# A change to a kernel

A Trainium2 kernel in raw Bass. Each change is traced through the code before it is run; then its result is given, and at the end why.

## The inputs

From the reference program:

~~~python
kernel_name = 'mk_flamingo_gated_d2_seqx_r8_9b69f9'
~~~

The reference program's inputs, by name, type and shape:

~~~text
x: float32 [32, 64, 128]
ctx_1024: float32 [32, 64, 128]
g_xattn: float32 [2]
g_ffn: float32 [2]
L0_xattn_Wq: float32 [128, 128]
L0_xattn_bq: float32 [128]
L0_xattn_Wk: float32 [128, 128]
L0_xattn_bk: float32 [128]
L0_xattn_Wv: float32 [128, 128]
L0_xattn_bv: float32 [128]
L0_xattn_Wo: float32 [128, 128]
L0_xattn_bo: float32 [128]
L0_ffn_Wr: float32 [128, 8]
L0_ffn_W1: float32 [8, 128, 512]
L0_ffn_b1: float32 [8, 512]
L0_ffn_W2: float32 [8, 512, 128]
L0_ffn_b2: float32 [8, 128]
L1_xattn_Wq: float32 [128, 128]
L1_xattn_bq: float32 [128]
L1_xattn_Wk: float32 [128, 128]
L1_xattn_bk: float32 [128]
L1_xattn_Wv: float32 [128, 128]
L1_xattn_bv: float32 [128]
L1_xattn_Wo: float32 [128, 128]
L1_xattn_bo: float32 [128]
L1_ffn_w_gate: float32 [352, 128]
L1_ffn_w_up: float32 [352, 128]
L1_ffn_w_down: float32 [128, 352]
~~~

## The kernel

This version passes the check below. Parts that the changes do not touch are left out, as marked.

~~~python
from contextlib import ExitStack
import numpy as np
import concourse.bass as bass
from concourse import mybir
F32 = mybir.dt.float32
I32 = mybir.dt.int32
ALU = mybir.AluOpType
ACT = mybir.ActivationFunctionType
AX = mybir.AxisListType.X
P = 128
B, S, D = 32, 64, 128
TILES = B * S // P
H, HD = 16, 8
E, FF, TOPK = 8, 512, 2
FC = FF // P
MLP = 352
MT = 3
BLK = 16
FINE = 2.0 ** 22
EPS = 1e-5
G4 = TILES // 4
PAIRS = TILES // 2
RPT = 2
MOE_TILES = (B * TOPK + E * (RPT - 1)) // RPT
SLOTS = RPT * MOE_TILES
NCOL = max(B, MOE_TILES)
NONE = B
WEXP = FF + FC * D + FC
DFT = 32
SPARE = RPT
ROWS = B + SPARE
RADIX = 64
FAR = 3.0e38
RPC = 4
CODES = SLOTS // RPC
CODE_MAX = RADIX ** RPC - 1
CTX_BANK = (4, 6, 7, 4)
TOP4 = 4
_COLS = [
# ... lines 40 to 46 left out
COL = {}
# ... lines 48 to 51 left out
NPAR = _n
NPAR_K, NPAR_A = COL["cos"][0], COL["wo0"][0]
class Steps:
    def __init__(self, eng, sem):
        self.eng, self.sem, self.base, self.n = eng, sem, 0, 0
    def at(self, base):
        self.base, self.n = base, 0
    def did(self, ins):
        ins.then_inc(self.sem, 1)
        self.n += 1
        return ins
    def mark(self, ins):
        self.did(ins)
        return self.base + self.n
    def after(self, count):
        self.eng.wait_ge(self.sem, count)
    def settle(self):
        self.eng.wait_ge(self.sem, self.base + self.n)
    def step(self, ins):
        self.did(ins)
        self.settle()
def build(nc, a):
    with ExitStack() as ctx:
        def sb(name, cols, dt=F32):
            return ctx.enter_context(nc.sbuf_tensor("s_" + name, [P] + list(cols), dt))
# ... lines 77 to 85 left out
        ps = ctx.enter_context(nc.psum_tensor("ps", [P, 8, 512], F32))
        def shaped(v, shape):
            if len(shape) == 1:
                return v
            names = "abcdef"[:len(shape)]
            return v.rearrange(f"p ({' '.join(names)}) -> p {' '.join(names)}", **dict(zip(names, shape)))
        def carve(start, *shape):
            return shaped(region[:, start:start + int(np.prod(shape))], shape)
        taken = [0]
        def sm(*shape):
            lo = taken[0]
            taken[0] += int(np.prod(shape))
            return shaped(small[:, lo:taken[0]], shape)
        def pc(name, parts=P):
            lo, hi = COL[name]
            return par[0:parts, lo:hi]
        def tile(v, t):
            return v[:, t, :] if isinstance(t, int) else v[:, bass.ds(t, 1), :].rearrange("p a d -> p (a d)")
# ... lines 104 to 124 left out
        NW = 2 * MT * P + MLP
        NB_W = NW // BLK
        wnat, wv, wm, wd_ = (carve(19712 + NW * i, NW) for i in range(4))
        wguT, wdT = carve(24320, 2 * MT * P), carve(25088, MT, D)
        xf, qf = carve(10240, TILES * P), carve(12288, B, 2, DFT)
        pp, pq = carve(14336, B, 2, DFT), carve(16384, B, 2, DFT)
# ... lines 131 to 140 left out
        hm, hd = ([carve(k + 2 * MLP * i, 2 * MLP) for i in range(2)] for k in range(12 * MLP, 20 * MLP, 4 * MLP))
        hT = [carve(7040 + 2 * MT * P * i, 2, MT, P) for i in range(2)]
        stats, mv, ve, rstd = sm(TILES, 6), sm(TILES, 2), sm(TILES), sm(TILES)
        negmean, shift, spare = sm(TILES), sm(TILES), sm(1)
# ... lines 145 to 157 left out
        NH = MLP // BLK
        hsc, hin = ([sm(2 * NH) for _ in range(3)] for _ in range(2))
        hmx = [sm(2 * NH, 2)[:, :, 0] for _ in range(3)]
        assert taken[0] <= 2136, taken[0]
        names = """ld_wk ld_par ld_x0 ld_x1 ld_ctx0 ld_ctx1 ld_ctx2 q_raw q_turned ld_rest ld_ctxn ld_wall ld_ffn kbd_first kbd_second kbd_done spare_zero vbd_zero vbd_half hmask_ready bias_rows bias_product bias_ready x_biased gates preloaded
# ... lines 163 to 170 left out
        y1_done y1_ready o_done x3_done
        xn_d xv_done xm_done xd_done xq_done xqt_done xqt_used gate_done gu_done sg_done hh_done hv_done hm_done hd_done hq_done ht_done ht_used dn_done x4_done out_done dve_d""".split()
        m = {n: ctx.enter_context(nc.semaphore(n)) for n in names}
        x_sem = [m["ld_x0"], m["ld_x1"]]
# ... lines 175 to 195 left out
        def powers(pool, g0, g1):
            ln["pool"] += 1
            pool.wait_ge(m["ve_ready"], 2 * ln["pool"])
            pool.tensor_tensor(rstd[:, g0:g1], ve[:, g0:g1], pc("half")[:, g0:g1], ALU.pow).then_inc(m["pow_done"], 1)
            pool.wait_ge(m["pow_done"], ln["pool"])
            pool.tensor_tensor(shift[:, g0:g1], negmean[:, g0:g1], rstd[:, g0:g1], ALU.mult).then_inc(m["rstd_ready"], 1)
        def blocks(z):
            return z.rearrange("p (n k) -> p n k", k=BLK)
        def spread(z, nblk):
            return z.unsqueeze(2).broadcast_to([P, nblk, BLK])
        def fp4_scale(eng, st, src, nblk, amax, sc, inv, v):
            st.step(eng.tensor_reduce(amax, blocks(src), AX, ALU.max, apply_absolute_value=True))
            st.step(eng.tensor_scalar(sc, amax, FINE / 6.0, FINE * 1e-12, ALU.mult, ALU.max))
            st.step(eng.reciprocal(inv, sc))
            return fp4_shrunk(eng, blocks(v), blocks(src), spread(inv, nblk))
        def fp4_shrunk(eng, out, src, inv):
            return eng.scalar_tensor_tensor(out, src, 1.0 - 2.0 ** -24, inv, ALU.mult, ALU.mult)
        def fp4_off(eng, out, mag, z):
            return eng.scalar_tensor_tensor(out, mag, 1.5, z, ALU.max, ALU.subtract)
        def fp4_round(eng, st, v, mag, diff):
            st.step(fp4_off(eng, diff, mag, v))
            return fp4_off(eng, diff, mag, diff)
        def fp4_unscale(eng, diff, sc, nblk, out):
            return eng.tensor_tensor(blocks(out), blocks(diff), spread(sc, nblk), ALU.mult)
        @block.sync
        def _(sp):
            xs = a["x"].rearrange("(t u) s d -> (u s) t d", u=2)
            sp.dma_start(par[:, 0:NPAR_K], a["par"][:, 0:NPAR_K]).then_inc(m["ld_wk"], 16)
            sp.dma_start(ctxS[:, 0:8 * S], a["ctxT"][:, 0:8 * S]).then_inc(m["ld_ctx0"], 16)
            sp.dma_start(par[:, NPAR_K:NPAR_A], a["par"][:, NPAR_K:NPAR_A]).then_inc(m["ld_par"], 16)
            sp.dma_start(ctxS[:, 8 * S:16 * S], a["ctxT"][:, 8 * S:16 * S]).then_inc(m["ld_ctx1"], 16)
            sp.dma_start(x[:, 0:TILES // 2, :], xs[:, 0:TILES // 2, :]).then_inc(m["ld_x0"], 16)
            sp.dma_start(ctxS[:, 16 * S:B * S], a["ctxT"][:, 16 * S:B * S]).then_inc(m["ld_ctx2"], 16)
            sp.dma_start(x[:, TILES // 2:TILES, :], xs[:, TILES // 2:TILES, :]).then_inc(m["ld_x1"], 16)
            sp.dma_start(par[:, NPAR_A:NPAR], a["par"][:, NPAR_A:NPAR]).then_inc(m["ld_rest"], 16)
            sp.dma_start(ctxN[:], a["ctx"].rearrange("(t u) s d -> (u s) t d", u=2)).then_inc(m["ld_ctxn"], 16)
            for e in range(E):
                sp.dma_start(wall[:, e, :], a["wall"][e]).then_inc(m["ld_wall"], 16)
            sp.wait_ge(m["x1_done"], TILES)
            sp.dma_start(wnat, a["ffn"]).then_inc(m["ld_ffn"], 16)
            sp.wait_ge(m["ld_wall"], 16 * E)
            sp.wait_ge(m["experts_ready"], 1)
            def feed(j):
                e = sp.value_load(experts[0:1, j:j + 1], min_val=0, max_val=E - 1)
                if j >= 6:
                    sp.wait_ge(m["y2_done"], j - 5)
                sp.dma_start(wbuf[j % 6], wall[:, bass.ds(e, 1), :].rearrange("p a w -> p (a w)")).then_inc(w_sem[j % 6], 16)
            for j in range(MOE_TILES):
                feed(j)
            out = a["out"].rearrange("(q t u) s d -> q (u s) t d", t=2, u=2)
            for q in range(PAIRS):
                sp.wait_ge(m["x4_done"], q + 1)
                sp.dma_start(out[q], x[:, 2 * q:2 * q + 2, :]).then_inc(m["out_done"], 16)
            sp.wait_ge(m["out_done"], 16 * PAIRS)
        @block.gpsimd
        def _(pool):
# ... lines 252 to 258 left out
            def bias_rows():
                pool.wait_ge(m["ld_rest"], 16)
                pool.tensor_copy(bvrep, pc("bv_col")[:, H:H + 1].broadcast_to([P, P])).then_inc(m["bias_rows"], 1)
                pool.tensor_copy(borow, pc("ident")[:, H:H + 1].broadcast_to([P, P])).then_inc(m["bias_rows"], 1)
            def head_blocks(g):
                pool.wait_ge(m["rope_sum"], g + 1)
                pool.wait_ge(m["s_done"], 4 * (g - 1))
                cols = kT[:, 8 * g:8 * g + 8, :].rearrange("p b s -> p (b s)")
                for j in range(8):
                    pool.tensor_scalar(kbd[g % 2][:, j, :], cols, hmask[:, j:j + 1], None, ALU.mult).then_inc(m["kbd_done"], 1)
# ... lines 269 to 277 left out
            def bias_added(g):
                pool.wait_ge(m["xn_a_late" if g >= 2 else "xn_a"], 4 * (g % 2) + 4)
                pool.wait_ge(m["bias_ready"], 1)
                pool.tensor_tensor(x[:, 4 * g:4 * g + 4, :], x[:, 4 * g:4 * g + 4, :],
                                   bout.unsqueeze(1).broadcast_to([P, 4, D]), ALU.add).then_inc(m["x_biased"], 1)
            def late_queries(g):
                for j, table in enumerate(("cos", "sin")):
                    pool.wait_ge(m["q_raw"], 2 * (g - 2) + j + 1)
                    pool.tensor_tensor(qraw[g - 2][j], qraw[g - 2][j], pc(table).unsqueeze(1).broadcast_to([P, 8, S]),
                                       ALU.mult).then_inc(m["q_turned"], 1)
                pool.wait_ge(m["q_turned"], 2 * (g - 1))
                pool.tensor_tensor(qT[:, 8 * g:8 * g + 8, :], qraw[g - 2][0], qraw[g - 2][1], ALU.add).then_inc(m["rope_sum"], 1)
# ... lines 290 to 302 left out
            pool.wait_ge(m["packed_ready"], 1)
            def gather(first, last):
                for i in range(first, last):
                    code = pool.value_load(packed[0:1, i:i + 1], min_val=0, max_val=CODE_MAX)
                    rows = [((code // RADIX ** k) % RADIX).with_bounds(min_val=0, max_val=ROWS - 1) for k in range(RPC)]
# ... lines 308 to 314 left out
            pool.wait_ge(m["wsc_ready"], 1)
            pool.tensor_tensor(blocks(wv), blocks(wnat), spread(win, NB_W), ALU.mult).then_inc(m["wv_ready"], 1)
            gather(6, 7)
            pool.wait_ge(m["wabs_ready"], 1)
            pool.tensor_tensor(blocks(wm), blocks(wm), spread(win, NB_W), ALU.mult).then_inc(m["wm_ready"], 1)
            gather(7, 8)
            pool.wait_ge(m["wm_ready"], 1)
            pool.tensor_scalar(wm, wm, FINE, 1.5, ALU.mult, ALU.max).then_inc(m["wm_ready"], 1)
            gather(8, 10)
            pool.wait_ge(m["wv_ready"], 1)
# ... lines 325 to 336 left out
            def values_added(q):
                pool.wait_ge(m["of_done"], 2 * q + 2)
                pool.tensor_tensor(of1[:, 2 * q:2 * q + 2, :], of1[:, 2 * q:2 * q + 2, :], of2[:, 2 * q:2 * q + 2, :],
                                   ALU.add).then_inc(m["of_ready"], 1)
            def x_unscale(g):
                pool.wait_ge(m["xd_done"], g + 1)
                fp4_unscale(pool, qd[g % 2], xsc[g % 2], 4 * D // BLK, qv[g % 2]).then_inc(m["xq_done"], 1)
            for q in range(PAIRS):
                values_added(q)
            powers(pool, 0, 4)
# ... lines 347 to 350 left out
            x_unscale(1)
            for q in range(1, PAIRS + 1):
                u = (q - 1) % 2
                pool.wait_ge(m["hd_done"], q)
                if q >= 3:
                    pool.wait_ge(m["ht_done"], q - 2)
                fp4_unscale(pool, hd[u], hsc[(q - 1) % 3], 2 * NH, hq[u].rearrange("p a n -> p (a n)")).then_inc(m["hq_done"], 1)
                if q in (2, 4):
                    x_unscale(q // 2 + 1)
        @block.scalar
        def _(act):
            def preload(function):
                act.activation(spare, pc("gate")[:, 0:1], function).then_inc(m["preloaded"], 1)
                preloads.append(function)
                act.wait_ge(m["preloaded"], len(preloads))
# ... lines 366 to 368 left out
            def values_kept(r):
                act.wait_ge(m["v_done"], r + 1)
                for half in range(2):
                    rows = slice(S * half, S * half + S)
                    src = ps[rows, 4 + r % 2, :].rearrange("p (b c h d) -> p b c h d", b=4, c=8, h=2)[:, :, :, half, :]
                    lo = (HD + 1) * half
                    act.copy(vbd[rows, 4 * r:4 * r + 4, :, lo:lo + HD], src).then_inc(m["v_used"], 1)
            def x_transposed(g):
                act.wait_ge(m["tr1"], g + 1)
                act.copy(xt[:, 512 * g:512 * g + 512], ps[:, 6 + g % 2, :]).then_inc(m["tr1_used"], 1)
            act.wait_ge(m["vbd_zero"], 2)
            act.wait_ge(m["vbd_half"], 2)
# ... lines 381 to 384 left out
            x_transposed(1)
            def key_blocks(g, first, last):
                act.wait_ge(m["hmask_ready"], 2)
                act.wait_ge(m["rope_sum"], g + 1)
                cols = kT[:, 8 * g:8 * g + 8, :].rearrange("p b s -> p (b s)")
                for j in range(first, last):
                    act.activation(kbd[g][:, j, :], cols, ACT.Identity, scale=hmask[:, j:j + 1]).then_inc(m["kbd_second" if g else "kbd_first"], 1)
            def late_projection(g):
                act.wait_ge(m["proj"], G4 + g + 1)
                col = COL["bias0"][0]
                for j in range(2):
                    act.activation(qraw[g - 2][j].rearrange("p b s -> p (b s)"), ps[:, 2 * g + j, :], ACT.Identity,
                                   bias=par[:, col + j:col + j + 1]).then_inc(m["q_raw"], 1)
# ... lines 398 to 405 left out
            def exponent(t):
                act.wait_ge(m["s_sub"], t + 1)
                act.activation(pr[t % 2], ssub[t % 2].rearrange("p h s -> p (h s)"), ACT.Exp, scale=scale).then_inc(m["exp_done"], 1)
            def probs_turned(t):
                for half in range(2):
                    act.wait_ge(m["tp_done"], 2 * t + (half + 1))
                    act.copy(pT[t % 2][:, 4 * half:4 * half + 4, :].rearrange("p a c -> p (a c)"),
                             ps[:, 4 + half, :]).then_inc(m["pt_done"], 1)
            def output_turned(t):
                act.wait_ge(m["at_done"], t + 1)
                act.copy(anT[t % 2], ps[:, 6 + t % 2, 2 * P:3 * P]).then_inc(m["at_copied"], 1)
            def context_turned(g):
                act.wait_ge(m["cf_done"], g + 1)
                act.copy(ctxF[:, 512 * g:512 * g + 512], ps[:, CTX_BANK[g], :]).then_inc(m["cf_used"], 1)
            def tokens_turned(g):
                act.wait_ge(m["tr2"], g + 1)
                act.copy(xt[:, 512 * g:512 * g + 512], ps[:, g, :]).then_inc(m["tr2_used"], 1)
            def kv_turned(n):
                act.wait_ge(m["kv_done"], n + 1)
                z, bank = (kf, 6 + n % 2) if n < G4 else (vf, 2 + n % 2)
                act.copy(z[:, 8 * (n % G4):8 * (n % G4) + 8].rearrange("p b c s -> p (b c s)"), ps[:, bank, :]).then_inc(m["kv_used"], 1)
            late_projection(2)
            exponent(0)
# ... lines 429 to 456 left out
            def gelu(j):
                act.wait_ge(m["h_done"], j + 1)
                for c in range(FC):
                    ins = act.activation(hg[j % 3][:, c, :], ps[:, j % 3, RPT * S * c:RPT * S * (c + 1)], ACT.Gelu,
                                         bias=wbuf[j % 6][:, FF + FC * D + c:FF + FC * D + c + 1])
                ins.then_inc(m["hg_done"], 1)
# ... lines 463 to 468 left out
            def weights_turned(g):
                act.wait_ge(m["wq_tr"], g + 1)
                dst = wdT.rearrange("p c d -> p (c d)") if g == 2 else wguT[:, MT * P * g:MT * P * (g + 1)]
                src = ps[:, 2 + g % 2, 0:MT * P]
                ins = act.activation(dst, src, ACT.Identity, scale=tg[:, 3:4]) if g == 2 else act.copy(dst, src)
                ins.then_inc(m["wq_used"], 1)
            def x_turned(g):
                act.wait_ge(m["xf_done"], g + 1)
                act.copy(xf[:, 512 * g:512 * g + 512], ps[:, 2 * (g % 2), :]).then_inc(m["xf_used"], 1)
            def sums_read(k):
                act.wait_ge(m["hs_done"], k + 1)
                if k:
                    act.wait_ge(m["hs_turned"], k)
                act.copy(cfs.rearrange("p k c -> p (k c)"), ps[:, 4 + k, :]).then_inc(m["hs_read"], 1)
            def sums_turned(k):
                act.wait_ge(m["hs_turned"], k + 1)
                if k:
                    act.wait_ge(m["corr_done"], k)
                act.copy(cfT.rearrange("p n c -> p (n c)"), ps[:, 6, 0:2 * P]).then_inc(m["cf_ready"], 1)
            def exp_lead(k):
                act.wait_ge(m["lead_ready"], k + 1)
                act.activation(ec, lead, ACT.Exp).then_inc(m["lead_exp"], 1)
            def turn_gx(k):
                act.wait_ge(m["lags_turned"], k + 1)
                if k:
                    act.wait_ge(m["g_done"], 4 * k)
                act.copy(gx, ps[:, 4 + 2 * k, 0:P].rearrange("p (t h) -> p t h", h=H).unsqueeze(3).broadcast_to([P, TILES // 2, H, HD])
                         ).then_inc(m["gx_ready"], 1)
            def y1_turned(g):
                act.wait_ge(m["y1_done"], g + 1)
                act.copy(y1.rearrange("p a b -> p (a b)"), ps[:, 4, :]).then_inc(m["y1_ready"], 1)
            kv_turned(2)
            kv_turned(3)
# ... lines 502 to 506 left out
            sums_turned(0)
            kv_turned(4)
            exp_lead(0)
            sums_read(1)
            sums_turned(1)
            turn_gx(0)
            kv_turned(5)
            exp_lead(1)
            kv_turned(6)
            turn_gx(1)
            kv_turned(7)
            preload(ACT.Silu)
            weights_turned(0)
            weights_turned(1)
            y1_turned(0)
            weights_turned(2)
            y1_turned(1)
            def turned_x(g):
                act.wait_ge(m["xqt_done"], g + 1)
                if g >= 2:
                    act.wait_ge(m["gu_done"], 2 * (g - 1))
                act.copy(xqT[g % 2], ps[:, 0, :]).then_inc(m["xqt_used"], 1)
            def silu(q):
                act.wait_ge(m["gate_done"], q + 1)
                act.activation(sg[q % 2], ps[:, 1:3, 0:MLP], ACT.Silu).then_inc(m["sg_done"], 1)
            def magnitude(q):
                act.wait_ge(m["hv_done"], q + 1)
                if q >= 2:
                    act.wait_ge(m["hd_done"], q - 1)
                act.activation(hm[q % 2], hh[q % 2].rearrange("p a n -> p (a n)"), ACT.Abs, scale=FINE).then_inc(m["hm_done"], 1)
            def x_magnitude(g):
                act.wait_ge(m["xv_done"], g + 1)
                if g >= 2:
                    act.wait_ge(m["xd_done"], g - 1)
                act.activation(qm[g % 2], qv[g % 2], ACT.Abs, scale=FINE).then_inc(m["xm_done"], 1)
            normalise(act, 0, 4, m["xn_d"], 11)
            y1_turned(2)
            normalise(act, 4, 8, m["xn_d"], 12)
            x_magnitude(0)
            y1_turned(3)
            turned_x(0)
            normalise(act, 8, 12, m["xn_d"], 13)
            silu(0)
            x_magnitude(1)
            normalise(act, 12, 16, m["xn_d"], 14)
            def finish(q):
                act.wait_ge(m["dn_done"], q + 1)
                act.copy(x[:, 2 * q:2 * q + 2, :].rearrange("p t d -> p (t d)"), ps[:, 7, 0:2 * D]).then_inc(m["x4_done"], 1)
            for q in range(PAIRS + 2):
                if q + 1 < PAIRS:
                    silu(q + 1)
                if q < PAIRS:
                    magnitude(q)
                if q in (1, 3):
                    x_magnitude((q + 3) // 2)
                if q >= 2:
                    finish(q - 2)
                if 1 <= q <= PAIRS:
                    act.wait_ge(m["ht_done"], q)
                    act.copy(hT[(q - 1) % 2].rearrange("p a k b -> p a (k b)"), ps[:, 5:7, 0:MT * P]).then_inc(m["ht_used"], 1)
                if q in (0, 2, 4):
                    turned_x(q // 2 + 1)
        @block.vector
        def _(dve):
            st = Steps(dve, m["dve_a"])
            dve.memset(vbd[0:S, :, :, HD + 1:2 * HD + 2], 0.0).then_inc(m["vbd_zero"], 1)
            dve.memset(vbd[0:S, :, :, HD:HD + 1], 1.0).then_inc(m["vbd_zero"], 1)
            dve.wait_ge(m["ld_par"], 16)
            dve.tensor_reduce(hsum, pc("ident").rearrange("p (h d) -> p h d", d=HD), AX, ALU.add).then_inc(m["hmask_ready"], 1)
            dve.wait_ge(m["hmask_ready"], 1)
            dve.tensor_tensor(hmask, hsum[:, 0:8], hsum[:, 8:H], ALU.add).then_inc(m["hmask_ready"], 1)
            for r in range(G4 + 2):
                if r in (1, 2):
                    dve.wait_ge(x_sem[r - 1], 16)
                    ln_stats(dve, st, 8 * (r - 1), 8 * r)
                col = COL["bias0"][0] + (2 if r < G4 else 0)
                dve.wait_ge(m["proj"], r + 1)
                if r >= 2:
                    dve.wait_ge(m["rope_sum"], r - 1)
                for j, table in enumerate(("cos", "sin")):
                    dve.scalar_tensor_tensor(
                        rt[r % 2][j], ps[:, 2 * (r % 2) + j, :].rearrange("p (b s) -> p b s", s=S), par[:, col + j:col + j + 1],
                        pc(table).unsqueeze(1).broadcast_to([P, 8, S]), ALU.add, ALU.mult).then_inc(m["rope_half"], 1)
                if r == 2:
                    dve.wait_ge(m["rope_sum"], 1)
                    dve.wait_ge(m["hmask_ready"], 2)
                    for j in range(4):
                        dve.tensor_scalar(kbd[0][:, j, :], kT[:, 0:8, :].rearrange("p b s -> p (b s)"), hmask[:, j:j + 1], None,
                                          ALU.mult).then_inc(m["kbd_first"], 1)
                if r == 3:
                    normalise(dve, TILES // 2, TILES, m["xn_a_late"], 2)
            def scores(u):
                return ps[:, 2 * u:2 * u + 2, :].rearrange("p a (h k) -> p (a h) k", k=S)
            def values_out(u):
                return ps[:, 6 + u, 0:H * (HD + 1)].rearrange("p (h d) -> p h d", d=HD + 1)
            def row_max(t):
                dve.wait_ge(m["s_done"], t + 1)
                dve.tensor_reduce(mx[t % 2], scores(t % 2), AX, ALU.max).then_inc(m["mx_done"], 1)
            def subtract(t):
                dve.wait_ge(m["mx_done"], t + 1)
                if t >= 2:
                    dve.wait_ge(m["exp_done"], t - 1)
                else:
                    dve.wait_ge(m["rope_sum"], G4 + 1 + t)
                dve.tensor_tensor(ssub[t % 2], scores(t % 2), mx[t % 2].unsqueeze(2).broadcast_to([P, H, S]),
                                  ALU.subtract).then_inc(m["s_sub"], 1)
            def inverse_sums(t):
                dve.wait_ge(m["pv_done"], t + 1)
                dve.reciprocal(rl[t % 2], values_out(t % 2)[:, :, HD]).then_inc(m["rl_done"], 1)
            def divide(t):
                dve.wait_ge(m["rl_done"], t + 1)
                dve.tensor_tensor(an[t % 2].rearrange("p (h d) -> p h d", d=HD), values_out(t % 2)[:, :, 0:HD],
                                  rl[t % 2].unsqueeze(2).broadcast_to([P, H, HD]), ALU.mult).then_inc(m["an_done"], 1)
            def add_out(t):
                dve.wait_ge(m["y_done"], t + 1)
                dve.wait_ge(m["x_biased"], t // 4 + 1)
                dve.scalar_tensor_tensor(x[:, t, :], ps[:, 6 + t % 2, 3 * P:4 * P], tg[:, 0:1], x[:, t, :],
                                         ALU.mult, ALU.add).then_inc(m["x1_done"], 1)
# ... lines 625 to 651 left out
            def pool_group(g):
                dve.wait_ge(m["tr2_used"], g + 1)
                dve.tensor_reduce(pooled[:, 8 * g:8 * g + 8], xt[:, 512 * g:512 * g + 512].rearrange("p (b s) -> p b s", s=S),
                                  AX, ALU.add).then_inc(m["pooled_ready"], 1)
            pool_group(0)
            normalise(dve, TILES - 1, TILES, m["xn_b_late"], 6)
# ... lines 658 to 660 left out
            dve.wait_ge(m["route_mm"], 1)
            sr.step(dve.tensor_scalar(lg[0:B], ps[0:B, 1, 0:E], 1.0 / S, None, ALU.mult))
            sr.step(dve.max(lmax[0:B], lg[0:B]))
            sr.step(dve.max_index(lidx[0:B], lmax[0:B], lg[0:B]))
            sr.step(dve.tensor_copy(lidf[0:B], lidx[0:B, 0:2]))
            for k in range(2):
                sr.did(dve.tensor_scalar(oh[0:B, k, :], pc("iota_e", B), lidf[0:B, k:k + 1], None, ALU.is_equal))
# ... lines 668 to 671 left out
            sr.did(dve.tensor_copy(rank[0:B], ps[0:B, 2, 0:E]))
            sr.step(dve.tensor_scalar(tcol[0:E], ps[0:E, 1, 0:NCOL], 1.0 / RPT, (RPT - 1) / (2.0 * RPT), ALU.mult, ALU.add))
            dve.tensor_scalar(tcol[0:E], tcol[0:E], 1.5 * 2 ** 23, 1.5 * 2 ** 23, ALU.add, ALU.subtract).then_inc(m["route_in"], 1)
            dve.wait_ge(m["le_ready"], 1)
            sr.step(dve.tensor_scalar(ls[0:B], le[0:B], 1.0, None, ALU.add))
            sr.step(dve.reciprocal(lw[0:B, 0:1], ls[0:B]))
            dve.wait_ge(m["route_mm"], 3)
            dve.tensor_tensor(tend[0:E], ps[0:E, 2, P:P + MOE_TILES], pc("iota_j", E), ALU.is_le).then_inc(m["route_in"], 1)
            sr.step(dve.scalar_tensor_tensor(base2[0:B], ps[0:B, 0, 0:E], float(RPT), rank[0:B], ALU.mult, ALU.add))
            for k in range(2):
                sr.did(dve.tensor_tensor(slot_t[0:B, k, :], oh[0:B, k, :], base2[0:B], ALU.mult))
            sr.settle()
            sr.step(dve.tensor_reduce(slot_k[0:B], slot_t[0:B], AX, ALU.add))
            dve.wait_ge(m["route_mm"], 4)
            dve.tensor_scalar(experts[0:1], ps[0:1, 3, 0:MOE_TILES], float(E - 1), None, ALU.min).then_inc(m["experts_ready"], 1)
# ... lines 687 to 689 left out
            dve.tensor_tensor(ohb[0:B], ohs[0:B, 0, :], ohs[0:B, 1, :], ALU.add).then_inc(m["route_in"], 1)
            sr.step(dve.tensor_tensor(lw[0:B, 1:2], le[0:B], lw[0:B, 0:1], ALU.mult))
            dve.wait_ge(m["route_mm"], 5)
            sr.step(dve.scalar_tensor_tensor(pk[0:1], ps[0:1, 0, 0:SLOTS], 0.0, pc("spare", 1), ALU.is_equal, ALU.mult))
            sr.step(dve.scalar_tensor_tensor(pk[0:1], ps[0:1, 0, 0:SLOTS], float(NONE), pk[0:1], ALU.add, ALU.add))
            slot = pk[0:1].rearrange("p (j k) -> p j k", k=RPC)
            high = slot[:, :, RPC - 1]
            for k in reversed(range(RPC - 1)):
                sr.step(dve.scalar_tensor_tensor(pk1[0:1], high, float(RADIX), slot[:, :, k], ALU.mult, ALU.add))
                high = pk1[0:1]
            dve.tensor_copy(packed[0:1], pk1[0:1]).then_inc(m["packed_ready"], 1)
            sr.did(dve.tensor_scalar(wt[0:B], oh[0:B, 0, :], lw[0:B, 0:1], None, ALU.mult))
            sr.step(dve.tensor_scalar(ohw[0:B], ohs[0:B, 0, :], lw[0:B, 0:1], None, ALU.mult))
            dve.scalar_tensor_tensor(wt[0:B], oh[0:B, 1, :], lw[0:B, 1:2], wt[0:B], ALU.mult, ALU.add).then_inc(m["wt_ready"], 1)
            dve.scalar_tensor_tensor(ohw[0:B], ohs[0:B, 1, :], lw[0:B, 1:2], ohw[0:B], ALU.mult, ALU.add).then_inc(m["wt_ready"], 1)
# ... lines 705 to 714 left out
            def rows_of(i):
                code = dve.value_load(packed[0:1, i:i + 1], min_val=0, max_val=CODE_MAX)
                return [((code // RADIX ** k) % RADIX).with_bounds(min_val=0, max_val=ROWS - 1) for k in range(RPC)]
# ... lines 718 to 726 left out
            for i in range(CODES):
# ... lines 728 to 731 left out
                if i == 1:
                    dve.wait_ge(m["ld_ffn"], 16)
                    sr.did(dve.tensor_reduce(wmx, blocks(wnat), AX, ALU.max, apply_absolute_value=True))
                if i == 2:
                    sr.settle()
                    sr.step(dve.tensor_scalar(wsc, wmx, FINE / 6.0, FINE * 1e-12, ALU.mult, ALU.max))
                    sr.did(dve.reciprocal(win, wsc))
                if i == 3:
# ... lines 740 to 743 left out
            def group(z, g):
                return z[:, 4 * g:4 * g + 4, :].rearrange("p t d -> p (t d)")
            def moe_out(g):
                dve.wait_ge(m["x2_tr"], g + 1)
                dve.scalar_tensor_tensor(group(x, g), ps[:, 4 + g % 2, :], tg[:, 1:2], group(x, g),
                                         ALU.mult, ALU.add).then_inc(m["x2_done"], 1)
                dve.wait_ge(m["x2_done"], g + 1)
                ln_stats(dve, dc, 4 * g, 4 * g + 4)
            def products(g):
                rows = slice(8 * g, 8 * g + 8)
                dve.wait_ge(m["q_done"], g + 1)
                dve.wait_ge(m["kv_used"], g + 1)
                qps = ps[:, 2 * (g % 2) + 1, :].rearrange("p (b c s) -> p b c s", c=2, s=DFT)
                for z, k in ((pp, kf[:, rows]), (pq, kf[:, rows, ::-1, :])):
                    dve.tensor_tensor(z[:, rows], qps, k, ALU.mult).then_inc(m["pp_done"], 1)
            def best_lags(k):
# ... lines 760 to 762 left out
                for b in range(2):
                    dc.did(dve.max(v8[:, b, :], corr[:, b, :]))
                dc.settle()
                dve.tensor_tensor(lead, corr, v8[:, :, 0:1].broadcast_to([P, 2, S]), ALU.subtract).then_inc(m["lead_ready"], 1)
                dc.step(dve.memset(v8[:, :, TOP4:8], FAR))
                for b in range(2):
                    dc.did(dve.match_replace(rest[:, b, :], v8[:, b, :], corr[:, b, :], -FAR))
                dc.settle()
                dve.wait_ge(m["lead_exp"], k + 1)
                dc.step(dve.scalar_tensor_tensor(sel, rest, -0.5 * FAR, ec, ALU.is_le, ALU.mult))
                dc.step(dve.tensor_reduce(s4, sel, AX, ALU.add))
                dc.step(dve.reciprocal(s4, s4))
                if k:
                    dve.wait_ge(m["lags_turned"], k)
                dve.tensor_tensor(gw, sel, s4.unsqueeze(2).broadcast_to([P, 2, S]), ALU.mult).then_inc(m["lags_ready"], 1)
            def roll_values(q):
                dve.wait_ge(m["kv_used"], G4 + q // 2 + 1)
                dve.wait_ge(m["g_done"], q + 1)
                rows = slice(4 * q, 4 * q + 4)
                for z, (o, v) in enumerate(((of1, vf[:, rows]), (of2, vf[:, rows, ::-1, :]))):
                    gps = ps[:, q % 2, :].rearrange("p (t z u c s) -> p z t u c s", t=2, z=2, u=2, c=2)[:, z]
                    dve.tensor_tensor(o[:, 2 * q:2 * q + 2, :], gps, v, ALU.mult).then_inc(m["of_done"], 1)
            def bias_added(g):
                dve.wait_ge(m["bo_scaled"], 1)
                dve.wait_ge(*((m["xn_c_late"], 4) if g == 3 else (m["xn_c"], 4 * g + 4)))
                dve.tensor_tensor(x[:, 4 * g:4 * g + 4, :], x[:, 4 * g:4 * g + 4, :],
                                  bo1g.unsqueeze(1).broadcast_to([P, 4, D]), ALU.add).then_inc(m["bo_added"], 1)
            for g in range(G4):
                moe_out(g)
            dve.tensor_scalar(bo1g, pc("bo1"), tg[:, 2:3], None, ALU.mult).then_inc(m["bo_scaled"], 1)
            products(0)
            bias_added(0)
            products(1)
            bias_added(1)
            products(2)
            bias_added(2)
            bias_added(3)
            products(3)
            best_lags(0)
            best_lags(1)
            for q in range(PAIRS):
                roll_values(q)
            dd = Steps(dve, m["dve_d"])
            def attention_out(g):
                dve.wait_ge(m["bo_added"], g + 1)
                dve.wait_ge(m["o_done"], g + 1)
                dve.scalar_tensor_tensor(group(x, g), ps[:, 5, :], tg[:, 2:3], group(x, g), ALU.mult, ALU.add).then_inc(m["x3_done"], 1)
            def x_stats(g):
                dve.wait_ge(m["x3_done"], g + 1)
                ln_stats(dve, dd, 4 * g, 4 * g + 4)
            def x_scale(g):
                u = g % 2
                dve.wait_ge(m["xn_d"], 4 * g + 4)
                if g >= 2:
                    dve.wait_ge(m["xqt_done"], g - 1)
                fp4_scale(dve, dd, xn[:, 4 * g:4 * g + 4, :].rearrange("p t d -> p (t d)"), 4 * D // BLK,
                          xmx[u], xsc[u], xin[u], qv[u]).then_inc(m["xv_done"], 1)
            def x_round(g):
                dve.wait_ge(m["xm_done"], g + 1)
                fp4_round(dve, dd, qv[g % 2], qm[g % 2], qd[g % 2]).then_inc(m["xd_done"], 1)
            def pair_step(q):
                u, w, n3 = q % 2, (q - 1) % 2, q % 3
                first, second = q < PAIRS, 1 <= q <= PAIRS
                if first:
                    dve.wait_ge(m["sg_done"], q + 1)
                    dve.wait_ge(m["gu_done"], q + 1)
                    dve.tensor_tensor(hh[u], sg[u], ps[:, 3:5, 0:MLP], ALU.mult).then_inc(m["hh_done"], 1)
                if first:
                    if q >= 3:
                        dve.wait_ge(m["hq_done"], q - 2)
                    dve.wait_ge(m["hh_done"], q + 1)
                    flat = hh[u].rearrange("p a n -> p (a n)")
                    dd.step(dve.tensor_reduce(hmx[n3], blocks(flat), AX, ALU.max, apply_absolute_value=True))
                    dd.step(dve.tensor_scalar(hsc[n3], hmx[n3], FINE / 6.0, FINE * 1e-12, ALU.mult, ALU.max))
                    dd.step(dve.reciprocal(hin[n3], hsc[n3]))
                if second:
                    dve.wait_ge(m["hm_done"], q)
                    dd.step(fp4_off(dve, hd[w], hm[w], hh[w].rearrange("p a n -> p (a n)")))
                    fp4_off(dve, hd[w], hm[w], hd[w]).then_inc(m["hd_done"], 1)
                if first:
                    fp4_shrunk(dve, blocks(flat), blocks(flat), spread(hin[n3], 2 * NH)).then_inc(m["hv_done"], 1)
            def out_and_stats(g):
                attention_out(g)
                x_stats(g)
            out_and_stats(0)
            out_and_stats(1)
            x_scale(0)
            x_round(0)
            out_and_stats(2)
            out_and_stats(3)
            x_scale(1)
            for q in range(PAIRS + 1):
                pair_step(q)
                if q in (0, 2, 4):
                    x_round(q // 2 + 1)
                if q in (1, 3):
                    x_scale((q + 3) // 2)
        @block.tensor
        def _(pe):
            mm, tr = pe.matmul, pe.transpose
            ident = pc("ident")
            def project(r):
                src = ctxT if r < G4 else shaped(xt[:, 0:B * S], (B, S))
                cols = src[:, 8 * (r % G4):8 * (r % G4) + 8, :].rearrange("p b s -> p (b s)")
                if r >= 2:
                    pe.wait_ge(m["rope_half"], 2 * (r - 1))
                w = ("wk0", "wk0r") if r < G4 else ("wq0", "wq0r")
                mm(ps[:, 2 * (r % 2), :], pc(w[0]), cols, start=True, stop=True)
                mm(ps[:, 2 * (r % 2) + 1, :], pc(w[1]), cols, start=True, stop=True).then_inc(m["proj"], 1)
            def values(r):
                if r >= 2:
                    pe.wait_ge(m["v_used"], 2 * (r - 1))
                for k in range(4):
                    for half in range(2):
                        ins = mm(ps[S * half:S * half + S, 4 + r % 2, D * k:D * k + D], ctxT[:, 4 * r + k, :], pc("wv0"),
                                 start=True, stop=True)
                ins.then_inc(m["v_done"], 1)
            def turn(g, src, bank, done):
                for k in range(4):
                    ins = tr(ps[:, bank, P * k:P * k + P], src[:, 4 * g + k, :], ident)
                ins.then_inc(done, 1)
            pe.wait_ge(m["spare_zero"], 1)
            zero = xt[:, B * S:ROWS * S]
            for _ in range(8):
                mm(ps[:, 7, 0:P], zero, zero, start=True, stop=True)
            pe.wait_ge(m["ld_wk"], 16)
            pe.wait_ge(m["ld_ctx0"], 16)
            project(0)
            pe.wait_ge(m["ld_par"], 16)
            values(0)
            values(1)
            pe.wait_ge(m["ld_ctx1"], 16)
            project(1)
            values(2)
            values(3)
            pe.wait_ge(m["ld_ctx2"], 16)
# ... lines 899 to 914 left out
            def late_project(g):
                pe.wait_ge(m["tr1_used"], g + 1 if g == 2 else G4)
                pe.wait_ge(m["v_used"], 4 * G4)
                cols = xt[:, 512 * g:512 * g + 512]
                mm(ps[:, 2 * g, :], pc("wq0"), cols, start=True, stop=True)
                mm(ps[:, 2 * g + 1, :], pc("wq0r"), cols, start=True, stop=True).then_inc(m["proj"], 1)
            def keep_clock(n, bank):
                for _ in range(n):
                    mm(ps[:, bank, 3 * P:4 * P], ident, pc("dft"), start=True, stop=True)
# ... lines 924 to 966 left out
            def turn_output(t):
                pe.wait_ge(m["an_done"], t + 1)
                tr(ps[:, 6 + t % 2, 2 * P:3 * P], an[t % 2], ident).then_inc(m["at_done"], 1)
            def project_out(t):
                pe.wait_ge(m["at_copied"], t + 1)
                mm(ps[:, 6 + t % 2, 3 * P:4 * P], anT[t % 2], pc("wo_t"), start=True, stop=True).then_inc(m["y_done"], 1)
            def normalised(t):
                if t < 8:
                    pe.wait_ge(m["xn_b"], t + 1)
                elif 12 <= t < TILES - 1:
                    pe.wait_ge(m["xn_b"], t - 3)
                else:
                    pe.wait_ge(m["xn_b_late"], t - 7 if t < 12 else 5)
            def pool_tokens(first, last):
                for t in range(first, last):
                    normalised(t)
                    ins = mm(ps[:, 5, 2 * (t - 8):2 * (t - 8) + 2], xn[:, t, :], pc("dft")[:, 0:P:S], start=True, stop=True)
                return ins
            def turn_tokens(g):
                for k in range(4):
                    normalised(4 * g + k)
                pe.wait_ge(m["s_sub"], TILES - 1 + g // 2)
                turn(g, xn, g, m["tr2"])
# ... lines 990 to 1011 left out
            project_out(TILES - 1)
            def context_tiles(first, last):
                pe.wait_ge(m["ld_ctxn"], 16)
                for n in range(first, last):
                    g = n // 4
                    if n == 4 or n == 8:
# ... lines 1018 to 1023 left out
            def frequency_bias(bank, n, rows=slice(0, 8)):
                pe.wait_ge(m["bias64_ready"], 1)
                out = ps[:, bank, :].rearrange("p (b c s) -> p b c s", c=2, s=DFT)[:, rows, 0, 0]
                return mm(out, ident, b64[:, n, rows], start=False, stop=True)
            def context_kv(n, first=0, last=4):
                bank = 6 + n % 2 if n < G4 else 2 + n % 2
                if first == 0:
                    pe.wait_ge(m["cf_used"], (2, 3, 3, G4)[n] if n < G4 else G4)
                    if 2 <= n < G4 or n >= G4 + 2:
# ... lines 1033 to 1037 left out
                lo = 512 * (n % G4)
                mm(ps[:, bank, P * first:P * last], pc("wk1" if n < G4 else "wv1"), ctxF[:, lo + P * first:lo + P * last], start=True, stop=False)
                ins = frequency_bias(bank, 1 + n // G4, slice(2 * first, 2 * last))
                if last == 4:
                    ins.then_inc(m["kv_done"], 1)
# ... lines 1043 to 1077 left out
            def hidden(j):
# ... lines 1079 to 1087 left out
                ins.then_inc(m["h_done"], 1)
            def second(j):
                w = wbuf[j % 6]
                pe.wait_ge(m["hg_done"], j + 1)
# ... lines 1092 to 1101 left out
            for j in range(MOE_TILES):
                if j + 2 < MOE_TILES:
                    hidden(j + 2)
                second(j)
            def turn_weights(g):
                pe.wait_ge(m["wq_ready"], 1)
                pe.wait_ge(*((m["wq_used"], 1) if g == 2 else (m["kv_used"], 7 + g)))
                for k in range(MT):
                    if g < 2:
                        ins = tr(ps[:, 2 + g % 2, P * k:P * k + P], wv[:, P * (MT * g + k):P * (MT * g + k) + P], ident)
                    else:
                        n = min(P, MLP - P * k)
                        lo = 2 * MT * P + P * k
                        ins = tr(ps[0:n, 2, P * k:P * k + P], wv[:, lo:lo + n], ident)
                ins.then_inc(m["wq_tr"], 1)
            def turn_experts(g):
                pe.wait_ge(m["acc_done"], SLOTS)
                if g >= 2:
                    pe.wait_ge(m["x2_done"], g - 1)
                for k in range(4):
                    ins = tr(ps[:, 4 + g % 2, P * k:P * k + P], acc[:, 8 * g + 2 * k:8 * g + 2 * k + 2, :].rearrange("p b s -> p (b s)"), ident)
                ins.then_inc(m["x2_tr"], 1)
# ... lines 1124 to 1130 left out
            def queries(g):
                pe.wait_ge(m["xf_used"], g + 1)
                if g >= 2:
                    pe.wait_ge(m["pp_done"], 2 * (g - 1))
                mm(ps[:, 2 * (g % 2) + 1, :], pc("wq1"), xf[:, 512 * g:512 * g + 512], start=True, stop=False)
                frequency_bias(2 * (g % 2) + 1, 0).then_inc(m["q_done"], 1)
# ... lines 1137 to 1155 left out
            def correlate(h):
                pe.wait_ge(m["cf_ready"], h + 1)
                pe.wait_ge(*((m["corr_read"], h) if h else (m["kv_used"], G4)))
                for n, w in enumerate(("idft_p", "idft_r")):
                    ins = mm(ps[:, 7, 0:P], cfT[:, n, :], pc(w), start=(n == 0), stop=(n == 1))
                ins.then_inc(m["corr_done"], 1)
# ... lines 1162 to 1185 left out
            def turn_lags(h):
                pe.wait_ge(m["lags_ready"], h + 1)
                pe.wait_ge(*((m["cf_ready"], 2) if h else (m["hs_read"], 1)))
                tr(ps[:, 4 + 2 * h, 0:P], gw.rearrange("p b s -> p (b s)"), ident).then_inc(m["lags_turned"], 1)
            def lag_index(t):
                return 2 * (t % 4) + t // 4 % 2
# ... lines 1192 to 1199 left out
            def out_product(g):
                pe.wait_ge(m["of_ready"], 2 * g + 2)
                pe.wait_ge(*((m["y1_ready"], g) if g else (m["gx_ready"], 1)))
                for k in range(4):
                    ins = mm(ps[:, 4, P * k:P * k + P], of1[:, 4 * g + k, :], pc("wo1"), start=True, stop=True)
                ins.then_inc(m["y1_done"], 1)
            def out_tokens(g):
                pe.wait_ge(m["y1_ready"], g + 1)
                if g:
                    pe.wait_ge(m["x3_done"], g)
                mm(ps[:, 5, :], pc("idft_o"), y1.rearrange("p a b -> p (a b)"), start=True, stop=True).then_inc(m["o_done"], 1)
# ... lines 1211 to 1223 left out
            out_tokens(0)
            spectrum(6)
            spectrum(7)
            out_product(1)
            turn_weights(2)
            out_tokens(1)
            out_product(2)
            out_tokens(2)
            out_product(3)
            out_tokens(3)
            keep_clock(4, 7)
            def turn_x(g):
                pe.wait_ge(m["xq_done"], g + 1)
                if g:
                    pe.wait_ge(m["xqt_used"], g)
                for k in range(4):
                    ins = tr(ps[:, 0, P * k:P * k + P], qv[g % 2][:, P * k:P * k + P], ident)
                ins.then_inc(m["xqt_done"], 1)
            def gate_up(q):
                pe.wait_ge(m["xqt_used"], q // 2 + 1)
                pe.wait_ge(*((m["sg_done"], q) if q else (m["of_done"], 2 * PAIRS)))
                pe.wait_ge(m["wq_used"], 3)
                for n in range(2):
                    if n:
                        pe.wait_ge(*((m["hh_done"], q) if q else (m["y1_ready"], G4)))
                    for t in range(2):
                        lo = P * (2 * (q % 2) + t)
                        ins = mm(ps[:, 1 + 2 * n + t, 0:MLP], xqT[(q // 2) % 2][:, lo:lo + P], wguT[:, MT * P * n:MT * P * n + MLP],
                                 start=True, stop=True)
                    ins.then_inc(m["gu_done" if n else "gate_done"], 1)
            def turn_h(q):
                pe.wait_ge(m["hq_done"], q + 1)
                if q:
                    pe.wait_ge(m["ht_used"], q)
                else:
                    pe.wait_ge(m["x3_done"], G4)
                for t in range(2):
                    for k in range(MT):
                        n = min(P, MLP - P * k)
                        ins = tr(ps[0:n, 5 + t, P * k:P * k + P], hq[q % 2][:, t, P * k:P * k + n], ident)
                ins.then_inc(m["ht_done"], 1)
            def down(q):
                pe.wait_ge(m["ht_used"], q + 1)
                if q:
                    pe.wait_ge(m["x4_done"], q)
                mm(ps[:, 7, 0:2 * D], ident, x[:, 2 * q:2 * q + 2, :].rearrange("p t d -> p (t d)"), start=True, stop=False)
                for t in range(2):
                    for k in range(MT):
                        n = min(P, MLP - P * k)
                        ins = mm(ps[:, 7, D * t:D * t + D], hT[q % 2][0:n, t, k, :], wdT[0:n, k, :],
                             start=False, stop=(t == 1 and k == MT - 1))
                ins.then_inc(m["dn_done"], 1)
            turn_x(0)
            keep_clock(2, 7)
            gate_up(0)
            for q in range(PAIRS + 2):
                if q + 1 < PAIRS:
                    gate_up(q + 1)
                if q >= 2:
                    down(q - 2)
                if 1 <= q <= PAIRS:
                    turn_h(q - 1)
                if q < 2:
                    keep_clock(4, 7)
                if PAIRS - 2 <= q <= PAIRS:
                    keep_clock(9 if q == PAIRS - 2 else 3, 0)
                if q in (0, 2, 4):
                    turn_x(q // 2 + 1)
def _constants():
    c = {}
    f = np.float32
    c["ident"] = np.eye(P)
    inv = 1.0 / 10000.0 ** (np.arange(0, HD, 2, dtype=f) / f(HD)).astype(f)
    ang = np.arange(S, dtype=f)[None] * np.tile(np.concatenate([inv, inv]).astype(f), H)[:, None]
    sign = np.where(np.arange(P) % HD < HD // 2, -1.0, 1.0)[:, None]
    c["cos"], c["sin"] = np.cos(ang.astype(np.float64)), np.sin(ang.astype(np.float64)) * sign
    sel = np.zeros((P, P))
    for r in range(P):
        q = r % 32
        h = q // 8 if q < 16 else q - 16 if q < 18 else 0
        sel[32 * (r // 32) + 16 + h, r] = 1.0
    c["sel"] = sel
    c["iota_e"] = np.tile(np.arange(E), (P, 1))
    c["iota_s"] = np.tile(np.arange(SLOTS), (P, 1))
    c["spare"] = np.tile(np.arange(SLOTS) % RPT, (P, 1))
    c["iota_j"] = np.tile(np.arange(MOE_TILES), (P, 1))
    c["iota_t"] = np.tile(np.arange(S), (P, 1))
    c["half"] = np.full((P, TILES), -0.5)
    c["ones"] = np.ones((P, P))
    r = np.arange(P)[:, None]
    c["before_b"] = r < np.arange(B)[None]
    c["before_e"] = r < np.arange(E)[None]
    c["upto_e"] = r <= np.arange(E)[None]
    c["bcol"] = r - float(NONE)
    j, t = np.arange(DFT)[:, None], np.arange(S)[None]
    th = 2 * np.pi * ((j * t) % S) / S
    alt = (-1.0) ** np.arange(S)
    cos, sin = np.cos(th), np.sin(th)
    fwd = np.concatenate([cos, -sin])
    fwd[DFT] = alt
    back = np.concatenate([2 * cos, -2 * sin]) / S
    back[0], back[DFT] = 1.0 / S, alt / S
    ip = np.concatenate([2 * cos, 2 * cos]) / S / HD
    ip[0], ip[DFT] = 1.0 / S / HD, alt / S / HD
    ir = np.concatenate([2 * sin, -2 * sin]) / S / HD
    ir[0] = ir[DFT] = 0.0
    g1 = np.concatenate([cos, cos])
    g1[DFT] = alt
    g2 = np.concatenate([-sin, sin])
    g2[0] = g2[DFT] = 0.0
    two = np.eye(2)
    c["dft"] = np.kron(two, fwd.T)
    c["idft_p"], c["idft_r"], c["idft_o"] = np.kron(two, ip), np.kron(two, ir), np.kron(two, back)
    c["dft_g"] = np.concatenate([np.kron(two, g1.T), np.kron(two, g2.T)], axis=1)
    heads = np.zeros((P, 15 * H))
    heads[np.arange(P), 7 * H + np.arange(P) // HD] = 1.0
    c["heads"] = heads
    return {k: np.asarray(v, f) for k, v in c.items()}
def kernel(**inputs):
    import concourse.bacc as bacc
    from concourse.bass_utils import run_bass_kernel_spmd as run
    z = {k: np.ascontiguousarray(v) for k, v in inputs.items()}
    partner = np.arange(D) ^ (HD // 2)
# ... lines 1347 to 1355 left out
    cols["gate"] = np.tile(np.stack([z["g_xattn"], z["g_ffn"]], axis=1).reshape(1, 4), (P, 1))
# ... lines 1357 to 1367 left out
    cols["bo1"] = np.tile(z["L1_xattn_bo"], (P, 1))
# ... lines 1369 to 1374 left out
    wall[:, :, FF + FC * D:] = z["L0_ffn_b1"].reshape(E, FC, P).transpose(0, 2, 1)
    ffn = np.zeros((P, 2 * MT * P + MLP), np.float32)
    for n, k in enumerate(("gate", "up")):
        w = np.zeros((MT * P, D), np.float32)
        w[0:MLP] = z["L1_ffn_w_" + k]
        ffn[:, MT * P * n:MT * P * (n + 1)] = w.reshape(MT, P, D).transpose(1, 0, 2).reshape(P, MT * D)
    ffn[:, 2 * MT * P:] = z["L1_ffn_w_down"]
    arrays = {
        "par": par, "x": z["x"], "ctx": z["ctx_1024"],
# ... lines 1384 to 1386 left out
    a = {k: nc.dram_tensor(k, v.shape, mybir.dt.from_np(v.dtype), kind="ExternalInput").ap() for k, v in arrays.items()}
    a["out"] = nc.dram_tensor("out", (B, S, D), F32, kind="ExternalOutput").ap()
# ... lines 1389 to 1392 left out
~~~

## The check

Each version is built for the chip and then run in the instruction-level simulator with its race detector on. The run must end, and the outputs must be finite and agree with the reference within bounds. A version can fail by a data race, a semaphore race, a deadlock, NaN or inf, wrong values, a read of memory that it has not written, or a refusal by the build. The simulator fills memory that was never written with NaN and refuses most reads of bytes that still belong to an earlier tile.

## Change 1, to the kernel above

~~~diff
--- before.py
+++ after.py
@@ -559,13 +559,14 @@
                     magnitude(q)
                 if q in (1, 3):
                     x_magnitude((q + 3) // 2)
-                if q >= 2:
-                    finish(q - 2)
-                if 1 <= q <= PAIRS:
-                    act.wait_ge(m["ht_done"], q)
-                    act.copy(hT[(q - 1) % 2].rearrange("p a k b -> p a (k b)"), ps[:, 5:7, 0:MT * P]).then_inc(m["ht_used"], 1)
                 if q in (0, 2, 4):
                     turned_x(q // 2 + 1)
+                if q >= 3:
+                    finish(q - 3)
+                if q >= 2:
+                    act.wait_ge(m["ht_done"], q - 1)
+                    act.copy(hT[q % 2].rearrange("p a k b -> p a (k b)"), ps[:, 5:7, 0:MT * P]).then_inc(m["ht_used"], 1)
+            finish(PAIRS - 1)
         @block.vector
         def _(dve):
             st = Steps(dve, m["dve_a"])
@@ -822,25 +823,23 @@
                 fp4_round(dve, dd, qv[g % 2], qm[g % 2], qd[g % 2]).then_inc(m["xd_done"], 1)
             def pair_step(q):
                 u, w, n3 = q % 2, (q - 1) % 2, q % 3
-                first, second = q < PAIRS, 1 <= q <= PAIRS
-                if first:
+                if q < PAIRS:
                     dve.wait_ge(m["sg_done"], q + 1)
                     dve.wait_ge(m["gu_done"], q + 1)
                     dve.tensor_tensor(hh[u], sg[u], ps[:, 3:5, 0:MLP], ALU.mult).then_inc(m["hh_done"], 1)
-                if first:
                     if q >= 3:
                         dve.wait_ge(m["hq_done"], q - 2)
                     dve.wait_ge(m["hh_done"], q + 1)
                     flat = hh[u].rearrange("p a n -> p (a n)")
-                    dd.step(dve.tensor_reduce(hmx[n3], blocks(flat), AX, ALU.max, apply_absolute_value=True))
+                    k = dd.mark(dve.tensor_reduce(hmx[n3], blocks(flat), AX, ALU.max, apply_absolute_value=True))
+                    dd.after(k)
                     dd.step(dve.tensor_scalar(hsc[n3], hmx[n3], FINE / 6.0, FINE * 1e-12, ALU.mult, ALU.max))
                     dd.step(dve.reciprocal(hin[n3], hsc[n3]))
-                if second:
+                    fp4_shrunk(dve, blocks(flat), blocks(flat), spread(hin[n3], 2 * NH)).then_inc(m["hv_done"], 1)
+                if 1 <= q <= PAIRS:
                     dve.wait_ge(m["hm_done"], q)
                     dd.step(fp4_off(dve, hd[w], hm[w], hh[w].rearrange("p a n -> p (a n)")))
                     fp4_off(dve, hd[w], hm[w], hd[w]).then_inc(m["hd_done"], 1)
-                if first:
-                    fp4_shrunk(dve, blocks(flat), blocks(flat), spread(hin[n3], 2 * NH)).then_inc(m["hv_done"], 1)
             def out_and_stats(g):
                 attention_out(g)
                 x_stats(g)
@@ -1276,19 +1275,19 @@
             turn_x(0)
             keep_clock(2, 7)
             gate_up(0)
-            for q in range(PAIRS + 2):
+            for q in range(PAIRS + 3):
                 if q + 1 < PAIRS:
                     gate_up(q + 1)
-                if q >= 2:
-                    down(q - 2)
-                if 1 <= q <= PAIRS:
-                    turn_h(q - 1)
+                if q in (0, 2, 4):
+                    turn_x(q // 2 + 1)
+                if q >= 3:
+                    down(q - 3)
+                if 2 <= q <= PAIRS + 1:
+                    turn_h(q - 2)
                 if q < 2:
                     keep_clock(4, 7)
                 if PAIRS - 2 <= q <= PAIRS:
                     keep_clock(9 if q == PAIRS - 2 else 3, 0)
-                if q in (0, 2, 4):
-                    turn_x(q // 2 + 1)
 def _constants():
     c = {}
     f = np.float32
~~~

### Trace

1. The diff, hunk by hunk.
   - Scalar loop: `turned_x` moves ahead of `finish` and of the `hT` copy. The copy falls one trip later, as `ht_done >= q - 1` into `hT[q % 2]` for q >= 2. `finish(q - 3)` runs for q >= 3, and `finish(PAIRS - 1)` follows the loop.
   - Vector `pair_step`: `fp4_shrunk` moves ahead of the two `fp4_off` operations on `hd[w]`. One `dd.step` becomes `mark` plus `after`. Buffers: `hh`, `hm`, `hd`, `hmx`, `hsc`, `hin`.
   - Tensor loop: 11 trips. `turn_x` moves up, `down(q - 3)` and `turn_h(q - 2)` lag by one more trip, and `keep_clock` stays. PSUM banks: 0, 1 to 4, 5, 6 and 7.

2. Counts. PAIRS = 16 // 2 = 8.
   - The Scalar loop has q = 0..9. Copies run at q = 2..9 and wait for `ht_done` 1..8, for pairs p = q - 2, and `hT[q % 2]` equals `hT[p % 2]`. `finish` takes 0..6 in the loop and 7 after it.
   - On the Tensor queue, `turn_h(0..7)` runs at q = 2..9 and `down(0..7)` at q = 3..10.
   - All eight pairs are served once, and `down(q)` reads `hT[q % 2]`, which agrees.

3. Is `k = dd.mark(...)` followed by `dd.after(k)` the same as `step`? `mark` returns `self.base + self.n` after `did`, and `settle` waits for that same value. They are equal.

4. Can the loop hang? Trip 0: `turn_x(1)` needs `xq_done` 2, so `x_round(1)`, which follows `pair_step(0)`. That step needs `sg_done` 1 and `gu_done` 1, both given before the loops. Nothing circular there.
   - Trip 2: `turn_x(2)` needs `xq_done` 3, so the GpSimd trip q = 2, so `hd_done` 2 from `pair_step(2)`. That step needs `gu_done` 3 (Tensor trip 1) and `hm_done` 2 (Scalar trip 1). `x_round(2)` needs `x_magnitude(2)`, on Scalar trip 1.
   - Trip 4: `turn_x(3)` needs the GpSimd trip q = 4, hence `hd_done` 4 and `ht_done` 2. `turn_h(1)` ran on Tensor trip 3, and `pair_step(4)` needs only `hq_done` 2 and trip-3 results.
   - Last trips: `down(p)` on trip p + 3 needs `ht_used` p + 1 and `x4_done` p, both from Scalar trip p + 2. `finish(p)` then runs on Scalar trip p + 3, or after the loop for p = 7. No cycle appears.

5. Do PSUM banks stay ordered? `turn_h(p)` rewrites banks 5 and 6 after `ht_used` p. `down(p)` rewrites bank 7 after `x4_done` p. `keep_clock` on bank 0 at q = 6 comes after `gate_up(7)`, which waited for `xqt_used` 4, the last read of bank 0. Bank 7 `keep_clock` runs at q = 0 and 1, before any `down`. All closed by waits.

6. `hT` rewrite: the copy for pair p follows `finish(p - 1)` on the Scalar queue, which waited for `dn_done` p. That covers `down(p - 2)`, the earlier reader. Closed.

7. `hh` with `fp4_shrunk` moved up: it works on `hh[u]` in place after `dd.step` on `hin`. The following `fp4_off` uses `hh[w]`, the other buffer. `magnitude(q)` waits for `hv_done` q + 1, and `pair_step(q + 1)` waits for `hm_done` q + 1. The next overwrite of `hh[u]`, in step q + 2, comes after that read has been settled by `dd.step`. Closed. `hm[q % 2]` is rewritten after `hd_done` q - 1. Closed.

8. Is `hd[w]` free when `pair_step(q)` writes pair q - 1 into it? Its former holder is pair q - 3, read by GpSimd in `fp4_unscale(pool, hd[u], ...)`, which increments `hq_done` to q - 2. For q = 3..7 the wait `dve.wait_ge(m["hq_done"], q - 2)` stands before the write: step 7 waits for 5, and pair 4 in `hd[0]` is done. That wait lies under `if q < PAIRS`, so step 8 skips it. Step 8 writes pair 7 into `hd[1]`, held before by pair 5, whose reading ends with `hq_done` 6. The last value waited for by Vector is 5. Does another path give 6?

9. Following the waits into step 8. It waits only for `hm_done` 8, from `magnitude(7)` on Scalar trip 7.
   - Before the change, Scalar trip 6 ended with `act.wait_ge(m["ht_done"], q)`, that is 6. `turn_h(5)` had waited for `hq_done` 6, so `magnitude(7)` carried the order to Vector.
   - After the change, trip 6 waits for `ht_done` q - 1 = 5, which means `turn_h(4)` and `hq_done` 5. The wait for 6 is on trip 7, behind `magnitude(7)`.

10. Other carriers.
    - `magnitude(7)` itself waits for `hv_done` 8 and `hd_done` 6. The latter says that pair 5 was written by Vector, not that GpSimd has read it.
    - Scalar trip 6 runs `finish(3)`, which waits for `dn_done` 4, so Tensor trip 6, before `turn_h(4)`.
    - `silu(7)` and `gu_done` 8 rest on `gate_up(7)` at the start of Tensor trip 6, after `turn_h(3)`, hence `hq_done` 4.
    - `xq_done` comes last at GpSimd trip q = 4, before pair 5.
    - Vector's x steps end after `pair_step(4)`.
    No printed wait reaches `hq_done` 6.

11. Result at the end of the loop: GpSimd's read of `hd[1]` for pair 5 and Vector's `fp4_off` write of `hd[1]` for pair 7 are unordered. The Trainium skill's overview says that engines run in parallel and synchronize only through semaphores, so the distance in time gives no order. Even if GpSimd usually finishes in time, no wait joins the two accesses.

12. The remaining reuse closes. `hsc[n3]` for step q holds pair q - 3, covered by `hq_done` q - 2 for q = 3..7, and step 8 writes no scale. `hq` is guarded by `ht_done` q - 2. `sg[q % 2]` is guarded through `gate_up(q - 1)`, which waited for `hh_done` q - 1. `qv` and `xqT` keep their `xqt_done` and `gu_done` waits.

13. Weighing: counts, PSUM banks and progress all hold, and no new operand or allocation appears. The one fault found is the write-after-read on `hd[1]` between GpSimd (pair 5) and Vector (pair 7), left open because the Scalar wait that formerly ordered it now follows `magnitude(7)`. The missing order exists on every schedule, though the overlap in time is only possible. The forecast is a report by the race detector; values would probably come out right otherwise.

Verdict before the run: it fails with a data race (chance of passing: 10 in 100).

### Result

The version failed with a data race.

~~~text
RaceCondition: Single-core race (core 0)
WRITE(s_region) without proper synchronization with prior op READ(s_region) which is Pool instruction #171, but this WRITE is only synchronized with Pool instructions through #170.
Prior Instruction I-1794 :  PL TensorTensor wait:S[ht_done]>=4 out=[dt.float32@s_region_set+3520:[[28480, 128], [1, 704]]] in=[dt.float32@s_region_set+6336:[[28480, 128], [1, 704]], dt.float32@s_small_set+1554:[[2136, 128], [1, 44], [0, 16]]] op=AluOpType.mult  update:S[hq_done]++1
Current Instruction I-4182 : DVE TensorScalarPtr wait:S[hm_done]>=8 out=[dt.float32@s_region_set+6336:[[28480, 128], [1, 704]]] in=[dt.float32@s_region_set+4928:[[28480, 128], [1, 704]], 1.5, dt.float32@s_region_set+2112:[[28480, 128], [1, 704]]] op0=AluOpType.max reverse0=False op1=AluOpType.subtract reverse1=False apply_transpose=False is_tensor_scalar_addr=False is_scalar_tensor_tensor=True is_tensor_tensor_scan=False negate_second_output=False  update:S[dve_d]++1
~~~

## Trying a fix

Steps 8 to 11 found this. The message's Pool read at offset 6336, under `ht_done` >= 4, is pair 5's `fp4_unscale` of `hd[1]`; the Vector write under `hm_done` >= 8 is step 8's. A repair must supply `hq_done` 6 before that write, even at q = PAIRS.

~~~diff
--- before.py
+++ after.py
@@ -839,4 +839,6 @@
                 if 1 <= q <= PAIRS:
                     dve.wait_ge(m["hm_done"], q)
+                    if q == PAIRS:
+                        dve.wait_ge(m["hq_done"], PAIRS - 2)
                     dd.step(fp4_off(dve, hd[w], hm[w], hh[w].rearrange("p a n -> p (a n)")))
                     fp4_off(dve, hd[w], hm[w], hd[w]).then_inc(m["hd_done"], 1)
~~~

Step 8 now waits for `hq_done` 6, raised when GpSimd finishes reading pair 5, so both `fp4_off` writes of `hd[1]` follow it. Progress holds: that GpSimd trip needs only `hd_done` 6 from step 6 and `ht_done` 4 from Tensor trip 5, neither resting on step 8. No count or allocation changes. The remaining risk is a second fault in the last trips, hidden by the stop; the printed buffer and bank waits there appear closed. Chance of passing: 92 in 100.

The patched version passed the check.

The patched version passed, so the added wait for `hq_done` 6 closes the reported race and the check found no further fault; it was not run on a chip. The patch cures the fault and adds only the missing order: at `q == PAIRS` Vector gives up starting `fp4_off` before GpSimd's read of pair 5 ends. Moving the wait `hq_done >= q - 2`, still guarded by `q >= 3`, out from under `if q < PAIRS` would give step 8 the same wait for 6; that version was not run.

## Why change 1 failed

When the last reader of a buffer is on another engine, the rewrite must be ordered after that read, for instance by a wait for the reader's count or through another engine's wait. The Trainium skill's overview says that engines run in parallel and synchronize only through semaphores, so a chip lacks the order too; an actual overlap was not run. In the passing kernel Vector skips the same wait in its last step. There Scalar's wait for `turn_h(5)`, placed before `magnitude(7)`, carried the order.

The trace in hindsight. The forecast was right, and by the real cause. Steps 8 and 9 decided it, and step 10's search for another carrier agrees with the message, which puts Vector one Pool instruction short. The result settles the doubt about another path to the missing count: there was none. That values "would probably come out right" stays a guess, since no run tested it. The trace named no second fault, and the patched version showed none.

To carry over. When a pipeline stage is delayed by one trip, recheck the drain trip: for each wait guarded by `q < PAIRS`, find which other engine's wait covered the buffer reuse there, and whether its count still reaches the last reader.
